# A change to a kernel

A Trainium2 kernel in raw Bass. Each change is traced through the code before it is run; then its result is given, and at the end why.

## The inputs

From the reference program:

~~~python
kernel_name = 'mk_adj_preln_d4_adj_r2_3e9f16'
~~~

The reference program's inputs, by name, type and shape:

~~~text
x: float32 [128, 128, 256]
adj: int32 [128, 128]
L0_gnn_W_heads: float32 [4, 256, 256]
L0_gnn_a_heads: float32 [4, 512]
L0_gnn_W_out: float32 [1024, 256]
L0_gnn_a_out: float32 [512]
L0_gnn_w1: float32 [256, 256]
L0_gnn_b1: float32 [256]
L0_gnn_w2: float32 [256, 256]
L0_gnn_b2: float32 [256]
L0_gnn_ln_gamma: float32 [256]
L0_gnn_ln_beta: float32 [256]
L1_gnn_Wq: float32 [256, 256]
L1_gnn_bq: float32 [256]
L1_gnn_Wk: float32 [256, 256]
L1_gnn_bk: float32 [256]
L1_gnn_Wv: float32 [256, 256]
L1_gnn_bv: float32 [256]
L1_gnn_Wo: float32 [256, 256]
L1_gnn_bo: float32 [256]
L2_gnn_W: float32 [256, 512]
L2_gnn_b: float32 [256]
L3_gnn_W: float32 [256, 128]
L3_gnn_a: float32 [2, 128, 1]
~~~

## The kernel

This version passes the check below. Parts that the changes do not touch are left out, as marked.

~~~python
import concourse.bass as bass
from concourse import mybir
from contextlib import ExitStack
ALU = mybir.AluOpType
ACT = mybir.ActivationFunctionType
AX = mybir.AxisListType
F32 = mybir.dt.float32
BF16 = mybir.dt.bfloat16
F32R = mybir.dt.float32r
I32 = mybir.dt.int32
EPS = 1e-5
MASKED = -1e11
SLOPE_L0 = 0.01
SLOPE_L3 = 0.2
HEADS_L1 = 8
# ... lines 16 to 35 stand in the diff
A_max A_exp A_recip A_norm A_pT A_attn
# ... lines 37 to 43 stand in the diff
E_stats3 E_moments3 E_var3 E_rstd3 E_z3 E_zT3 E_hT3 E_h E_hc E_fhi E_frest E_fmid E_fcopy E_fT E_fTc E_s E_slope E_leaky E_max E_exp E_recip E_pT E_attn
E_o E_left E_right
""".split()
def gnn_stack(nc, x, adj, w_heads, a_heads, w_out, a_out, w1, b1, w2, b2, gamma, beta,
              wqT, bq, wkT, bk, wvT, bv, woT, bo, wijT, b_l2, w_l3, a_l3, out):
    GRAPHS, N, D = x.shape
    P = 128
    assert N == P and D == 2 * P
    K = D // P
    H0 = w_heads.shape[0]
    HD = H0 * D
    KH = HD // P
    DH = D // HEADS_L1
    HPC = P // DH
    F3 = w_l3.shape[1]
    SCALE = float(DH) ** -0.5
    with ExitStack() as ctx:
        def sb(name, shape, dt=F32):
            return ctx.enter_context(nc.sbuf_tensor(name, shape, dt))
        def ps(name, shape):
            return ctx.enter_context(nc.psum_tensor(name, shape, F32))
        def sem(name):
            return ctx.enter_context(nc.semaphore(name))
        ident = sb("ident", [P, P])
# ... lines 68 to 74 stand in the diff
        mask = sb("mask", [P, P], BF16)
        deg = sb("deg", [P, 1])
        minus_half = sb("minus_half", [P, 1])
        eps = sb("eps", [P, 1])
        zeros = sb("zeros", [P, 2 * H0])
        wh_w = sb("wh_w", [P, K, H0, D])
        wa_w = sb("wa_w", [P, K, P])
        a0_b = sb("a0_b", [P, H0, 2 * D])
        wout_w = sb("wout_w", [P, KH, D + 2])
        aout_b = sb("aout_b", [P, 2 * D])
        w1_w = sb("w1_w", [P, K, D])
        w2_w = sb("w2_w", [P, K, D])
# ... lines 87 to 92 left out
        wv_w = sb("wv_w", [P, K, D])
        wo_w = sb("wo_w", [P, K, D])
        bq_c = sb("bq_c", [P, K])
        bk_c = sb("bk_c", [P, K])
        bv_b = sb("bv_b", [P, D])
        bo_b = sb("bo_b", [P, D])
        wij_w = sb("wij_w", [P, K, 2 * D])
        bl2_b = sb("bl2_b", [P, D])
        w3_w = sb("w3_w", [P, K, F3 + 2])
        a3_b = sb("a3_b", [P, 2 * F3])
        deg_bl2 = sb("deg_bl2", [P, D])
        products = sb("products", [P, D])
        def high_low(name, shape):
            return sb(name + "_high", shape, F32R), sb(name + "_low", shape, F32R)
# ... lines 107 to 112 stand in the diff
        A_st, A_mv, A_ve, A_rs = sb("A_st", [P, 6]), sb("A_mv", [P, 2]), sb("A_ve", [P, 1]), sb("A_rs", [P, 1])
        A_z, A_hT = sb("A_z_t", [P, D]), sb("A_hT_t", [P, D])
        A_hl = high_low("A_hT", [P, D])
        A_f = sb("A_f_t", [P, 2 * H0])
        A_f3, A_frest = sb("A_f3", [P, 3 * 2 * H0], BF16), sb("A_frest_t", [P, 2 * H0])
        A_fT = sb("A_fT_t", [P, P], BF16)
        A_l = sb("A_l", [P, H0, P])
        A_m, A_sum, A_rec = sb("A_m", [P, H0]), sb("A_sum_t", [P, H0]), sb("A_rec", [P, H0])
        whs = sb("whs", [P, H0, D])
        attnT = sb("attnT", [P, H0, P])
        B_e = sb("B_e", [P, HD])
        B_hl = high_low("B_h", [P, HD])
        wh2 = sb("wh2", [P, D + 2])
        C_f3, C_frest, C_fT = sb("C_f3", [P, 3 * 2], BF16), sb("C_frest_t", [P, 2]), sb("C_fT_t", [P, P], BF16)
        C_l, C_aT = sb("C_l", [P, P]), sb("C_aT", [P, P])
        C_m, C_sum, C_rec = sb("C_m", [P, 1]), sb("C_sum", [P, 1]), sb("C_rec", [P, 1])
        C_e, C_h, C_hb, C_hT, C_hid = (sb(n, [P, D]) for n in ("C_e", "C_h_t", "C_hb_t", "C_hT_t", "C_hid_t"))
        C_hl = high_low("C_hid", [P, D])
        C_y, C_g = sb("C_y_t", [P, D]), sb("C_g_t", [P, D])
# ... lines 132 to 139 stand in the diff
        F_m, F_rec = sb("F_m", [P, HEADS_L1]), sb("F_rec", [P, HEADS_L1])
        F_o = sb("F_o_t", [P, D])
        F_hl = high_low("F_oT", [P, D])
        E_st, E_mv, E_ve, E_rs = sb("E_st", [P, 6]), sb("E_mv", [P, 2]), sb("E_ve", [P, 1]), sb("E_rs", [P, 1])
        E_z, E_hT = sb("E_z_t", [P, D]), sb("E_hT_t", [P, D])
        E_hl = high_low("E_h", [P, D])
        E_ahl = high_low("E_ah", [P, 2 * D])
        E_h = sb("E_h_t", [P, F3 + 2])
        E_f3, E_frest, E_fT = sb("E_f3", [P, 3 * 2], BF16), sb("E_frest_t", [P, 2]), sb("E_fT_t", [P, P], BF16)
        E_l, E_aT = sb("E_l", [P, P]), sb("E_aT", [P, P])
        E_m, E_sum, E_rec = sb("E_m_t", [P, 1]), sb("E_sum", [P, 1]), sb("E_rec", [P, 1])
        pA = ps("pA", [P, 2, 512])
        pB = ps("pB", [P, 2, 512])
        pC = ps("pC", [P, 512])
        pF = ps("pF", [P, 2, 512])
        pE = ps("pE", [P, 512])
        S = {name: sem(name) for name in STEP_SEMAPHORES}
        weights_loaded = sem("weights_loaded")
        zeroed = sem("zeroed")
        consts_built = sem("consts_built")
# ... lines 160 to 168 left out
        def done(eng, name, g):
            eng.wait_ge(S[name], g + 1)
        def done_apart(eng, name, g):
            eng.wait_ge(consts_built, BUILT)
            done(eng, name, g)
        def done_before(eng, name, g):
            if not (isinstance(g, int) and g == 0):
                eng.wait_ge(S[name], g)
        def done_in_round(eng, name, chain, g, back=0):
# ... lines 178 to 192 left out
        small_loads = [
            (b1_c[:, :], b1),
            (bq_c[:, :], bq),
            (bk_c[:, :], bk),
# ... lines 197 to 202 left out
            (aout_b[:, :], a_out.partition_broadcast(P)),
            (a3_b[:, :], a_l3.rearrange("t f one -> (t f one)").partition_broadcast(P)),
            (a0_b[:, :, :].rearrange("p h d -> p (h d)"), a_heads.rearrange("h d -> (h d)").partition_broadcast(P)),
        ]
        loads = [(adj_i[:, :], adj)]
        loads += [(wh_w[:, c, :, :], w_heads[:, c * P:(c + 1) * P, :].rearrange("h p d -> p h d")) for c in range(K)]
        loads += [(wout_w[:, :, 0:D], w_out.rearrange("(k p) d -> p k d", p=P)),
# ... lines 210 to 217 stand in the diff
        def _(sp):
            for dst, src in loads:
                sp.dma_start(dst, src).then_inc(weights_loaded, 16)
            def load(g, freed):
                if freed:
                    sp.wait_ge(stored, 16 * (g - SLOTS + 1))
                if not (isinstance(g, int) and g == 0):
                    sp.wait_ge(x_loaded, 16 * g)
                sp.dma_start(slot(g), x[g]).then_inc(x_loaded, 16)
            def store(g):
                done(sp, "E_left", g)
                done(sp, "E_right", g)
# ... lines 230 to 234 left out
                load(g + SLOTS, freed=True)
            for g in range(GRAPHS - SLOTS, GRAPHS):
                sp.wait_ge(stored, 16 * g)
                store(g)
            sp.wait_ge(stored, 16 * GRAPHS)
        @block.gpsimd
        def _(pool):
# ... lines 242 to 248 stand in the diff
            for t in (A_fT, C_fT, E_fT):
                pool.memset(t[:, :], 0.0).then_inc(zeroed, 1)
            pool.memset(wa_w[:, :, :], 0.0).then_inc(zeroed, 1)
            pool.memset(D_v[:, :, :], 1.0).then_inc(zeroed, 1)
# ... lines 253 to 264 stand in the diff
                                       base=-part * logits, pattern=[[-1, logits], [0, P]], channel_multiplier=1)\
                        .then_inc(consts_built, 1)
                    built += 1
                    pool.wait_ge(consts_built, built)
            assert built == BUILT
            pool.wait_ge(weights_loaded, LOADED)
            def rstd(chain, suffix, mv, ve, rs):
                def step(g):
                    done(pool, chain + "_moments" + suffix, g)
                    pool.tensor_tensor(ve[:, :], mv[:, 1:2], eps[:, :], ALU.add).then_inc(S[chain + "_var" + suffix], 1)
# ... lines 275 to 278 left out
            def split_in_three(chain, after, f, f3, rest):
# ... lines 280 to 282 left out
                def step(g):
                    done(pool, after, g)
                    pool.tensor_tensor(f3[:, 0:n], f, zero, ALU.add).then_inc(signal("_fhi"), 1)
                    done(pool, chain + "_fhi", g)
                    pool.tensor_tensor(rest[:, :], f, f3[:, 0:n], ALU.subtract).then_inc(signal("_frest"), 1)
                    done(pool, chain + "_frest", g)
                    pool.tensor_tensor(f3[:, n:2 * n], rest[:, :], zero, ALU.add).then_inc(signal("_fmid"), 1)
# ... lines 290 to 293 left out
            def low_part(after, signal, hl, x, cols):
                def step(g):
                    done(pool, after, g)
                    pool.tensor_tensor(hl[1][:, cols], x[:, cols], hl[0][:, cols].bitcast(F32), ALU.subtract)\
                        .then_inc(S[signal], 1)
                return step
            def C_xb(g):
                done(pool, "A_z", g)
                pool.tensor_tensor(slot(g), slot(g), beta_b[:, :], ALU.add).then_inc(S["C_xb"], 1)
            def C_hb_step(g):
                done(pool, "C_h", g)
                pool.tensor_tensor(C_hb[:, :], C_h[:, :], b2_b[:, :], ALU.add).then_inc(S["C_hb"], 1)
            def D_xb(g):
                done(pool, "D_z", g)
                pool.tensor_tensor(slot(g), slot(g), bo_b[:, :], ALU.add).then_inc(S["D_xb"], 1)
            def E_xb(g):
                done(pool, "E_z", g)
                pool.tensor_tensor(slot(g), slot(g), deg_bl2[:, :], ALU.add).then_inc(S["E_xb"], 1)
            def E_right(g):
                done(pool, "E_hc", g)
                done(pool, "E_z3", g)
                right = xs[:, g % SLOTS, F3:D]
                pool.tensor_tensor(right, right, E_h[:, 0:F3], ALU.add).then_inc(S["E_right"], 1)
            rounds(pool, POOL_ORDER, {
                "A_rstd": rstd("A", "", A_mv, A_ve, A_rs), "C_rstd": rstd("C", "", C_mv, C_ve, C_rs),
                "D_rstd": rstd("D", "", D_mv, D_ve, D_rs), "E_rstd": rstd("E", "", E_mv, E_ve, E_rs),
                "E_rstd3": rstd("E", "3", E_mv, E_ve, E_rs),
                "A_fcopy": split_in_three("A", "A_fc", A_f[:, :], A_f3, A_frest),
                "C_fcopy": split_in_three("C", "B_whc", wh2[:, D:D + 2], C_f3, C_frest),
                "E_fcopy": split_in_three("E", "E_hc", E_h[:, F3:F3 + 2], E_f3, E_frest),
# ... lines 324 to 329 stand in the diff
        def _(act):
            for dst, src in small_loads:
                act.dma_start(dst, src).then_inc(weights_loaded, 16)
            act.wait_ge(weights_loaded, LOADED)
            act.wait_ge(bq_scaled, 1)
            def relu_copy(after, signal, dst, src):
                def step(g):
                    done(act, after, g)
                    act.activation(dst, src, ACT.Relu).then_inc(S[signal], 1)
                return step
            def copy(after, signal, dst, src):
                def step(g):
                    done(act, after, g)
                    act.activation(dst, src, ACT.Copy).then_inc(S[signal], 1)
                return step
            def A_whc_hi(g):
                done(act, "A_wh_hi", g)
                done_before(act, "B_o", g)
                act.activation(whs[:, 2:4, :].rearrange("p h d -> p (h d)"), pA[:, 1, :], ACT.Copy).then_inc(S["A_whc_hi"], 1)
            def A_whc_lo(g):
                done(act, "A_wh_lo", g)
                act.activation(whs[:, 0:2, :].rearrange("p h d -> p (h d)"), pA[:, 0, :], ACT.Copy).then_inc(S["A_whc_lo"], 1)
            def A_slope(g):
                done(act, "A_s", g)
                act.activation(A_l[:, :, :].rearrange("p h m -> p (h m)"), pA[:, 0, :], ACT.Copy, scale=SLOPE_L0)\
                   .then_inc(S["A_slope"], 1)
            def A_exp(g):
                done(act, "A_max", g)
                for h in range(H0):
                    last = act.activation(A_l[:, h, :], A_l[:, h, :], ACT.Exp, bias=A_m[:, h:h + 1],
                                          accum_out=A_sum[:, h:h + 1])
                last.then_inc(S["A_exp"], 1)
            def A_attn(g):
                done(act, "A_pT", g)
                done_before(act, "B_o", g)
                act.activation(attnT[:, :, :].rearrange("p h m -> p (h m)"), pA[:, 1, :], ACT.Copy).then_inc(S["A_attn"], 1)
            def B_exp(g):
# ... lines 367 to 370 left out
                act.activation(B_e[:, :], B_e[:, :], ACT.Exp, scale=-1.0).then_inc(S["B_exp"], 1)
            def B_whc(g):
                done(act, "B_wh", g)
                done_before(act, "C_o", g)
                act.activation(wh2[:, :], pB[:, 0, 0:D + 2], ACT.Copy).then_inc(S["B_whc"], 1)
            def slope(chain, dst, src, alpha):
                def step(g):
                    done(act, chain + "_s", g)
                    act.activation(dst, src, ACT.Copy, scale=alpha).then_inc(S[chain + "_slope"], 1)
                return step
            def exp_and_sum(chain, t, minus_max, total):
                def step(g):
                    done(act, chain + "_max", g)
                    act.activation(t[:, :], t[:, :], ACT.Exp, bias=minus_max[:, :], accum_out=total[:, :])\
                       .then_inc(S[chain + "_exp"], 1)
                return step
            def C_oexp(g):
                done(act, "C_o", g)
                done(act, "C_recip", g)
                act.activation(C_e[:, :], pC[:, 0:D], ACT.Exp, scale=C_rec[:, :]).then_inc(S["C_oexp"], 1)
            def C_hidc(g):
# ... lines 392 to 404 stand in the diff
                    last = act.activation(F_s[:, h, :], pF[:, h // HPC, (h % HPC) * P:(h % HPC + 1) * P], ACT.Exp,
                                          bias=F_m[:, h:h + 1])
                last.then_inc(S["F_exp"], 1)
            def E_hc(g):
                done(act, "E_h", g)
                done_before(act, "E_right", g)
                act.activation(E_h[:, :], pE[:, 0:F3 + 2], ACT.Copy).then_inc(S["E_hc"], 1)
            rounds(act, ACT_ORDER, {
                "A_hT": relu_copy("A_zT", "A_hT", A_hT[:, :], pA[:, 0, 0:D]),
                "A_whc_hi": A_whc_hi, "A_whc_lo": A_whc_lo, "A_slope": A_slope, "A_exp": A_exp, "A_attn": A_attn,
                "A_fc": copy("A_f", "A_fc", A_f[:, :], pA[:, 0, 0:2 * H0]),
                "A_high": copy("A_hT", "A_high", A_hl[0][:, :], A_hT[:, :]),
                "B_exp": B_exp, "B_high": copy("B_h", "B_high", B_hl[0][:, :], B_e[:, :]), "B_whc": B_whc,
                "C_slope": slope("C", C_l[:, :], pC[:, 0:P], SLOPE_L0),
                "C_exp": exp_and_sum("C", C_l, C_m, C_sum),
                "C_attn": copy("C_pT", "C_attn", C_aT[:, :], pC[:, P:2 * P]),
                "C_oexp": C_oexp,
# ... lines 422 to 428 stand in the diff
                "E_high": relu_copy("E_z", "E_high", E_hl[0][:, :], E_z[:, :]),
                "E_ahhigh": copy("E_ah", "E_ahhigh", E_ahl[0][:, :], pE[:, :]),
                "E_hT3": relu_copy("E_zT3", "E_hT3", E_hT[:, :], pE[:, D:2 * D]),
                "E_hc": E_hc,
                "E_slope": slope("E", E_l[:, :], pE[:, 384:512], SLOPE_L3),
                "E_exp": exp_and_sum("E", E_l, E_m, E_sum),
                "E_attn": copy("E_pT", "E_attn", E_aT[:, :], pE[:, 256:384]),
            })
        @block.vector
        def _(dve):
            dve.wait_ge(weights_loaded, LOADED)
            dve.wait_ge(consts_built, BUILT)
            dve.tensor_copy(adj_f[:, :], adj_i[:, :]).then_inc(adj_ready, 1)
            dve.wait_ge(adj_ready, 1)
            dve.tensor_reduce(deg[:, :], adj_f[:, :], AX.X, ALU.add).then_inc(dve_setup, 1)
            dve.tensor_scalar(products[:, 0:P], adj_f[:, :], 0.0, -1.0, ALU.is_gt, ALU.add).then_inc(deg_ready, 1)
            dve.wait_ge(deg_ready, 1)
            dve.tensor_scalar(mask[:, :], products[:, 0:P], -MASKED, None, ALU.mult).then_inc(dve_setup, 1)
            dve.tensor_copy(ident_bf[:, :], ident[:, :]).then_inc(dve_setup, 1)
            dve.tensor_scalar(bq_c[:, :], bq_c[:, :], SCALE, None, ALU.mult).then_inc(bq_scaled, 1)
            dve.wait_ge(dve_setup, 3)
            dve.tensor_scalar(deg_bl2[:, :], bl2_b[:, :], deg[:, 0:1], None, ALU.mult).then_inc(dve_setup, 1)
            dve.tensor_scalar(adj_deg[:, P:2 * P], ident[:, :], deg[:, 0:1], None, ALU.mult).then_inc(dve_setup, 1)
            count = 5
            dots = [(wh_w[:, c, h, :], a0_b[:, h, t * D:(t + 1) * D], wa_w[:, c, t * H0 + h:t * H0 + h + 1])
                    for c in range(K) for h in range(H0) for t in range(2)]
            dots += [(wout_w[:, c, 0:D], aout_b[:, t * D:(t + 1) * D], wout_w[:, c, D + t:D + t + 1])
                     for c in range(KH) for t in range(2)]
            dots += [(w3_w[:, c, 0:F3], a3_b[:, t * F3:(t + 1) * F3], w3_w[:, c, F3 + t:F3 + t + 1])
                     for c in range(K) for t in range(2)]
            for w, a, dot in dots:
                dve.tensor_tensor_reduce(products[:, 0:a.shape[1]], w, a, 1.0, 0.0, ALU.mult, ALU.add, dot)\
                   .then_inc(dve_setup, 1)
                count += 1
                dve.wait_ge(dve_setup, count)
# ... lines 464 to 470 stand in the diff
                dve.tensor_copy(flat(high), flat(w)).then_inc(dve_setup, 1)
                count += 1
            dve.wait_ge(dve_setup, count)
            for w, (high, low) in splits:
                dve.tensor_tensor(flat(low), flat(w), flat(high).bitcast(F32), ALU.subtract).then_inc(dve_setup, 1)
                count += 1
            assert count == DVE_SETUP
            def stats(chain, suffix, x, st, after):
                def step(g):
                    dve.wait_ge(consts_built, BUILT)
# ... lines 481 to 488 left out
            def normalise(chain, suffix, z, mv, rs):
                def step(g):
                    done(dve, chain + "_rstd" + suffix, g)
                    dve.tensor_scalar(z[:, :], slot(g), mv[:, 0:1], rs[:, 0:1], ALU.subtract, ALU.mult)\
                       .then_inc(S[chain + "_z" + suffix], 1)
                return step
            def copy(after, signal, dst, src):
                def step(g):
                    done(dve, after, g)
                    dve.tensor_copy(dst, src).then_inc(S[signal], 1)
                return step
            def low_part(after, signal, hl, x, cols):
                def step(g):
                    done(dve, after, g)
                    dve.tensor_tensor(hl[1][:, cols], x[:, cols], hl[0][:, cols].bitcast(F32), ALU.subtract)\
                       .then_inc(S[signal], 1)
                return step
            def A_leaky(g):
                done(dve, "A_slope", g)
                flat = A_l[:, :, :].rearrange("p h m -> p (h m)")
                dve.tensor_tensor(flat, pA[:, 0, :], flat, ALU.max).then_inc(S["A_leaky"], 1)
            def A_max(g):
                done(dve, "A_leaky", g)
                dve.tensor_reduce(A_m[:, :], A_l[:, :, :], AX.X, ALU.max, negate=True).then_inc(S["A_max"], 1)
            def A_norm(g):
                done(dve, "A_recip", g)
                dve.tensor_tensor(A_l[:, :, :], A_l[:, :, :], A_rec[:, :].unsqueeze(2).to_broadcast([P, H0, P]), ALU.mult)\
                   .then_inc(S["A_norm"], 1)
            def B_h(g):
                done(dve, "B_exp", g)
                dve.scalar_tensor_tensor(out=B_e[:, :], in0=B_e[:, :], scalar=-1.0,
                                         in1=pB[:, :, :].rearrange("p b n -> p (b n)"),
                                         op0=ALU.add, op1=ALU.max).then_inc(S["B_h"], 1)
# ... lines 522 to 536 left out
            def C_min(g):
                done(dve, "C_oexp", g)
                dve.tensor_scalar(C_e[:, :], C_e[:, :], 1.0, -1.0, ALU.min, ALU.add).then_inc(S["C_min"], 1)
            def C_h_step(g):
                done(dve, "C_min", g)
                done_before(dve, "C_hb", g)
                dve.scalar_tensor_tensor(out=C_h[:, :], in0=pC[:, 0:D], scalar=C_rec[:, :], in1=C_e[:, :],
                                         op0=ALU.mult, op1=ALU.max).then_inc(S["C_h"], 1)
            def C_y_step(g):
                done(dve, "C_ffn", g)
                done(dve, "C_hb", g)
                dve.tensor_tensor(C_y[:, :], pC[:, D:2 * D], C_hb[:, :], ALU.add).then_inc(S["C_y"], 1)
            def C_g_step(g):
                done(dve, "C_moments", g)
                dve.scalar_tensor_tensor(out=C_g[:, :], in0=C_y[:, :], scalar=C_mv[:, 0:1], in1=gamma_b[:, :],
                                         op0=ALU.subtract, op1=ALU.mult).then_inc(S["C_g"], 1)
            def C_x1(g):
                done(dve, "C_g", g)
                done(dve, "C_rstd", g)
# ... lines 556 to 570 stand in the diff
                heads = lambda t: t.rearrange("p (h d) -> p h d", h=HEADS_L1)
                dve.tensor_tensor(D_v[:, 0:HEADS_L1, 0:DH], heads(pB[:, 1, D:2 * D]), heads(bv_b[:, :]), ALU.add)\
                   .then_inc(S["D_vc"], 1)
            def F_max(g):
                done(dve, "F_s", g)
                s = pF[:, :, :].rearrange("p b (h n) -> p (b h) n", n=P)
                dve.tensor_reduce(F_m[:, :], s, AX.X, ALU.max, negate=True).then_inc(S["F_max"], 1)
            def F_recip(g):
                done(dve, "F_o", g)
                o = pF[:, :, :].rearrange("p b (h d) -> p (b h) d", d=P)
                dve.reciprocal(F_rec[:, :].unsqueeze(2), o[:, :, DH:DH + 1]).then_inc(S["F_recip"], 1)
            def F_on(g):
                done(dve, "F_recip", g)
                o = pF[:, :, :].rearrange("p b (h d) -> p (b h) d", d=P)
                dve.tensor_tensor(F_o[:, :].rearrange("p (h d) -> p h d", h=HEADS_L1), o[:, :, 0:DH],
                                  F_rec[:, :].unsqueeze(2).to_broadcast([P, HEADS_L1, DH]), ALU.mult)\
                   .then_inc(S["F_on"], 1)
            def F_x2(g):
                done(dve, "F_out", g)
                done(dve, "D_xb", g)
                dve.tensor_tensor(slot(g), pF[:, 1, D:2 * D], slot(g), ALU.add).then_inc(S["F_x2"], 1)
            def E_low_step(g):
                done(dve, "E_high", g)
                dve.scalar_tensor_tensor(out=E_hl[1][:, :], in0=E_z[:, :], scalar=0.0, in1=E_hl[0][:, :].bitcast(F32),
                                         op0=ALU.max, op1=ALU.subtract).then_inc(S["E_low"], 1)
            def E_x3(g):
                done(dve, "E_m", g)
                done(dve, "E_xb", g)
                dve.tensor_tensor(slot(g), pE[:, 0:D], slot(g), ALU.add).then_inc(S["E_x3"], 1)
            def E_left(g):
                done(dve, "E_o", g)
                done(dve, "E_recip", g)
                left = xs[:, g % SLOTS, 0:F3]
                dve.scalar_tensor_tensor(out=left, in0=pE[:, 384:512], scalar=E_rec[:, :], in1=left,
                                         op0=ALU.mult, op1=ALU.add).then_inc(S["E_left"], 1)
            rounds(dve, DVE_ORDER, {
                "A_stats": stats("A", "", slot, A_st, lambda g: dve.wait_ge(x_loaded, 16 * (g + 1))),
                "A_moments": moments("A", "", A_st, A_mv), "A_z": normalise("A", "", A_z, A_mv, A_rs),
                "A_fTc": copy("A_fT", "A_fTc", A_fT[0:3 * 2 * H0, :], pA[0:3 * 2 * H0, 1, 0:P // 2].bitcast(BF16)),
                "A_leaky": A_leaky, "A_max": A_max, "A_recip": recip("A", A_rec, A_sum), "A_norm": A_norm,
                "B_h": B_h, "B_low": low_part("B_high", "B_low", B_hl, B_e, slice(0, HD // 2)),
                "C_fTc": copy("C_fT", "C_fTc", C_fT[0:6, :], pC[0:6, D:D + P // 2].bitcast(BF16)),
                "C_leaky": leaky("C", C_l, pC[:, 0:P]), "C_max": minus_max("C", C_m, C_l),
                "C_recip": recip("C", C_rec, C_sum), "C_min": C_min, "C_h": C_h_step, "C_y": C_y_step,
                "C_stats": stats("C", "", lambda g: C_y[:, :], C_st, lambda g: done(dve, "C_y", g)),
# ... lines 616 to 622 stand in the diff
                "E_low": E_low_step, "E_ahlow": low_part("E_ahhigh", "E_ahlow", E_ahl, pE, slice(0, 2 * D)),
                "E_x3": E_x3,
                "E_stats3": stats("E", "3", slot, E_st, lambda g: done(dve, "E_x3", g)),
                "E_moments3": moments("E", "3", E_st, E_mv), "E_z3": normalise("E", "3", E_z, E_mv, E_rs),
                "E_fTc": copy("E_fT", "E_fTc", E_fT[0:6, :], pE[0:6, 256:256 + P // 2].bitcast(BF16)),
                "E_leaky": leaky("E", E_l, pE[:, 384:512]), "E_max": minus_max("E", E_m, E_l),
                "E_recip": recip("E", E_rec, E_sum), "E_left": E_left,
            })
        @block.tensor
        def _(pe):
            pe.wait_ge(consts_built, BUILT)
# ... lines 634 to 636 left out
            pe.wait_ge(dve_setup, DVE_SETUP)
            def transposes(dst, src, n):
                for j in range(n):
                    last = pe.transpose(dst[:, j * P:(j + 1) * P], src[:, j * P:(j + 1) * P], ident[:, :])
                return last
            def add_mask(dst, heads):
                m = mask[:, :] if heads == 1 else mask[:, :].unsqueeze(1).to_broadcast([P, heads, P])
                pe.matmul(dst, ident_bf[:, :], m, start=True, stop=False)
            def project(dst, hT, w):
# ... lines 646 to 657 stand in the diff
                                            w_hl[0][:, k, :], w_hl[1][:, k, :]) for k in range(K)])
            def A_zT(g):
                done(pe, "A_z", g)
                done_before(pe, "A_attn", g)
                transposes(pA[:, 0, :], A_z, K).then_inc(S["A_zT"], 1)
            def A_f(g):
                done(pe, "A_hT", g)
                project(pA[:, 0, 0:P], A_hT, wa_w).then_inc(S["A_f"], 1)
            def A_wh_hi(g):
                done(pe, "A_low", g)
                wh = [w[:, :, 2:4, :].rearrange("p k h d -> p k (h d)") for w in wh_hl]
                split_project(pA[:, 1, :], A_hl, wh).then_inc(S["A_wh_hi"], 1)
            def A_wh_lo(g):
                done(pe, "A_fc", g)
                wh = [w[:, :, 0:2, :].rearrange("p k h d -> p k (h d)") for w in wh_hl]
                split_project(pA[:, 0, :], A_hl, wh).then_inc(S["A_wh_lo"], 1)
            def logits_transposed(dst, f3):
                n = f3.shape[1]
                return pe.transpose(dst[0:n, 0:P // 2].bitcast(BF16), f3[:, :], ident_bf[:, :])
            def A_fT_step(g):
                done(pe, "A_fcopy", g)
                done(pe, "A_whc_hi", g)
                logits_transposed(pA[:, 1, :], A_f3).then_inc(S["A_fT"], 1)
            def A_s(g):
# ... lines 682 to 685 left out
                for h in range(H0):
                    last = pe.matmul(pA[:, 0, h * P:(h + 1) * P], pick0[:, H0 + h, :], A_fT[:, :],
                                     start=False, stop=(h == H0 - 1))
                last.then_inc(S["A_s"], 1)
            def A_pT(g):
                done(pe, "A_norm", g)
                transposes(pA[:, 1, :], A_l[:, :, :].rearrange("p h m -> p (h m)"), H0).then_inc(S["A_pT"], 1)
            def B_o(g):
# ... lines 694 to 696 left out
                for k in range(KH):
                    h, c = k // K, k % K
                    last = pe.matmul(pB[:, k // 4, (k % 4) * P:(k % 4 + 1) * P], whs[:, h, c * P:(c + 1) * P],
                                     attnT[:, h, :], start=True, stop=True)
                last.then_inc(S["B_o"], 1)
            def B_wh(part):
                def step(g):
# ... lines 704 to 707 left out
                    for k in range(part * KH // 4, (part + 1) * KH // 4):
                        high, low = (t[:, k * P:(k + 1) * P] for t in B_hl)
                        for i, (a, w) in enumerate(((high, wout_hl[0]), (high, wout_hl[1]), (low, wout_hl[0]))):
                            last = pe.matmul(pB[:, 0, 0:D + 2], a, w[:, k, :],
                                             start=(k == 0 and i == 0), stop=(k == KH - 1 and i == 2))
                    if part == 3:
                        last.then_inc(S["B_wh"], 1)
                return step
            def C_fT_step(g):
                done(pe, "C_fcopy", g)
                done_before(pe, "C_y", g)
                logits_transposed(pC[:, D:2 * D], C_f3).then_inc(S["C_fT"], 1)
            def one_head(dst, fT, signal):
                add_mask(dst, 1)
                pe.matmul(dst, fT[:, :], pick[:, 0, :], start=False, stop=False)
                pe.matmul(dst, pick[:, 1, :], fT[:, :], start=False, stop=True).then_inc(S[signal], 1)
            def C_s(g):
                done(pe, "C_fTc", g)
                one_head(pC[:, 0:P], C_fT, "C_s")
            def C_pT(g):
                done(pe, "C_exp", g)
                pe.transpose(pC[:, P:2 * P], C_l[:, :], ident[:, :]).then_inc(S["C_pT"], 1)
            def C_o(g):
                done(pe, "C_attn", g)
                pe.matmul(pC[:, 0:D], C_aT[:, :], wh2[:, 0:D], start=True, stop=True).then_inc(S["C_o"], 1)
            def C_hT_step(g):
                done(pe, "C_h", g)
                transposes(pC[:, D:2 * D], C_h, K).then_inc(S["C_hT"], 1)
            def transposed_product(dst, w, hT):
                for c in range(K):
                    for k in range(K):
                        last = pe.matmul(dst[:, c * P:(c + 1) * P], w[:, k, c * P:(c + 1) * P], hT[:, k * P:(k + 1) * P],
                                         start=(k == 0), stop=(k == K - 1))
                return last
            def C_hid_step(g):
                done(pe, "C_hTc", g)
                transposed_product(pC[:, 0:D], w1_w, C_hT).then_inc(S["C_hid"], 1)
            def C_ffn(g):
                done(pe, "C_low", g)
                split_project(pC[:, D:2 * D], C_hl, w2_hl).then_inc(S["C_ffn"], 1)
            def D_zT(g):
                done(pe, "D_z", g)
                done_in_round(pe, "B_h", "D", g)
                transposes(pB[:, 1, :], D_z, K).then_inc(S["D_zT"], 1)
            def D_q_step(g):
                done(pe, "D_kc", g)
                done(pe, "D_vc", g)
                transposed_product(pB[:, 1, 0:D], wq_w, D_hT).then_inc(S["D_q"], 1)
            def D_k_step(g):
# ... lines 757 to 772 stand in the diff
            def F_pT_step(g):
                done(pe, "F_exp", g)
                transposes(pF[:, :, :].rearrange("p b n -> p (b n)"), F_s[:, :, :].rearrange("p h m -> p (h m)"), HEADS_L1)\
                    .then_inc(S["F_pT"], 1)
            def F_o_step(c):
                def step(g):
                    if c == 0:
                        done(pe, "D_vc", g)
                        done(pe, "F_pTc", g)
                    v = D_v[:, :, :].rearrange("p h d -> p (h d)")
                    for h in range(c * HPC, (c + 1) * HPC):
                        last = pe.matmul(pF[:, c, (h % HPC) * P:(h % HPC + 1) * P], F_pT[:, h, :],
                                         v[:, h * (DH + 1):h * (DH + 1) + P], start=True, stop=True)
                    if c == K - 1:
                        last.then_inc(S["F_o"], 1)
                return step
            def F_oT_step(g):
                done(pe, "F_on", g)
                transposes(pF[:, 1, :], F_o, K).then_inc(S["F_oT"], 1)
            def F_out(g):
                done(pe, "F_low", g)
                split_project(pF[:, 1, D:2 * D], F_hl, wo_hl).then_inc(S["F_out"], 1)
            def E_ah(g):
                done(pe, "E_low", g)
                done_before(pe, "E_left", g)
                for c in range(K):
                    for i, h in enumerate(E_hl):
                        last = pe.matmul(pE[:, c * D:(c + 1) * D], h[:, c * P:(c + 1) * P], adj_deg[:, :],
                                         start=(i == 0), stop=(i == 1))
                last.then_inc(S["E_ah"], 1)
            def E_m(g):
                done(pe, "E_ahlow", g)
                split_product(pE[:, 0:D], [(*(t[:, c * D + side * P:c * D + (side + 1) * P] for t in E_ahl),
                                            *(w[:, c, (1 - side) * D:(2 - side) * D] for w in wij_hl))
                                           for c in range(K) for side in range(2)]).then_inc(S["E_m"], 1)
            def E_zT3(g):
                done(pe, "E_z3", g)
                transposes(pE[:, D:2 * D], E_z, K).then_inc(S["E_zT3"], 1)
            def E_h_step(g):
                done(pe, "E_hT3", g)
                project(pE[:, 0:F3 + 2], E_hT, w3_w).then_inc(S["E_h"], 1)
            def E_fT_step(g):
                done(pe, "E_fcopy", g)
                logits_transposed(pE[:, 256:384], E_f3).then_inc(S["E_fT"], 1)
            def E_s(g):
                done(pe, "E_fTc", g)
                one_head(pE[:, 384:512], E_fT, "E_s")
            def E_pT(g):
                done(pe, "E_exp", g)
                pe.transpose(pE[:, 256:384], E_l[:, :], ident[:, :]).then_inc(S["E_pT"], 1)
            def E_o(g):
                done(pe, "E_attn", g)
                pe.matmul(pE[:, 384:512], E_aT[:, :], E_h[:, 0:F3], start=True, stop=True).then_inc(S["E_o"], 1)
# ... lines 826 to 869 left out
~~~

## The check

Each version is built for the chip and then run in the instruction-level simulator with its race detector on. The run must end, and the outputs must be finite and agree with the reference within bounds. A version can fail by a data race, a semaphore race, a deadlock, NaN or inf, wrong values, a read of memory that it has not written, or a refusal by the build. The simulator fills memory that was never written with NaN and refuses most reads of bytes that still belong to an earlier tile. The race detector takes semaphore waits and drains, with what follows from them, as order. Queue order serves between TensorE's matmuls and transposes, except in the row-tile case below; on another engine it does not order a compute instruction's write after an earlier compute instruction's read, whatever the distance. It also counts as data races, when nothing orders them, two engines on one PSUM bank and 32-partition quadrant, reads included; two matmuls from different row tiles of one tiling mode into one bank and quadrant; and two Pool instructions in which different Q7 cores both read or both write the same 16 partitions, the cores being counted from each operand's start partition. A wait on an engine's compute instruction covers its earlier compute instructions. Most reads of SBUF or PSUM bytes last written under another tensor's name are refused, padding included.

## Change 1, to the kernel above

~~~diff
--- before.py
+++ after.py
@@ -16,20 +16,21 @@
 SLOTS = 8
 CHAINS = "ABCDFE"
 PE_ORDER = """
-F_s.0 C_fT F_s C_s A_zT B_o A_f E_ah A_wh_hi F_pT E_m C_pT A_wh_lo F_o.0 A_fT C_o D_zT A_s E_zT3 F_o E_h C_hT
-D_k.0 C_hid E_fT D_kv B_wh.0 F_oT E_s B_wh.1 A_pT C_ffn D_q B_wh.2 E_pT F_out B_wh E_o
+F_s.0 B_o F_s E_ah C_fT A_zT C_s A_f D_zT A_wh_hi A_wh_lo C_pT E_m A_fT F_pT A_s C_o F_o.0 E_zT3 D_k.0 E_h
+C_hT F_o D_kv C_hid E_fT A_pT D_q F_oT E_s B_wh.0 C_ffn B_wh.1 F_out E_pT B_wh.2 E_o B_wh
 """.split()
 ACT_ORDER = """
-E_high A_hT C_slope A_high F_exp E_ahhigh C_exp A_fc B_exp F_pTc C_attn A_whc_hi A_whc_lo B_high C_oexp
-A_slope E_hT3 D_hT E_hc C_hTc A_exp C_hidc C_high E_slope F_high E_exp D_qc A_attn E_attn B_whc
+E_high B_exp A_hT A_high E_ahhigh C_slope A_fc B_high C_exp F_exp C_attn A_whc_hi A_whc_lo D_hT F_pTc A_slope
+C_oexp E_hT3 D_high A_exp E_hc C_hTc D_kc C_hidc C_high E_slope F_high A_attn D_qc E_exp D_qhigh E_attn B_whc
 """.split()
 DVE_ORDER = """
-E_stats A_stats E_moments A_moments D_stats C_fTc A_z D_moments E_z F_max E_low C_leaky C_max D_z E_ahlow
-C_recip E_x3 E_stats3 B_h E_moments3 A_fTc E_z3 B_low C_min C_h A_leaky A_max F_recip F_on E_fTc A_recip
-A_norm D_kc E_leaky D_vc F_low E_max C_y C_stats C_moments C_g C_x1 F_x2 E_recip E_left
+E_stats D_stats A_stats D_moments E_moments A_moments E_z D_z E_low A_z F_max C_fTc B_h C_leaky C_max C_recip
+E_ahlow A_fTc E_x3 E_stats3 E_moments3 E_z3 A_leaky C_min A_max C_h B_low A_recip F_recip A_norm F_on D_vc
+E_fTc D_khigh D_klow E_leaky F_low E_max C_y C_stats C_moments F_x2 E_recip C_g E_left C_x1
 """.split()
 POOL_ORDER = """
-C_fcopy A_rstd E_rstd A_low D_rstd E_xb A_fcopy E_rstd3 E_fcopy D_xb C_hb C_xb C_low B_low2 C_rstd E_right
+E_rstd D_rstd A_rstd C_fcopy A_low E_xb A_fcopy E_rstd3 C_xb D_xb D_low E_fcopy C_hb C_low B_low2 E_right
+D_qlow C_rstd
 """.split()
 STEP_SEMAPHORES = """
 A_stats A_moments A_var A_rstd A_z A_zT A_hT A_high A_low A_f A_fc A_fhi A_frest A_fmid A_fcopy A_wh_hi A_wh_lo A_whc_hi A_whc_lo A_fT A_fTc A_s A_slope A_leaky
@@ -37,7 +38,7 @@
 B_o B_neg B_exp B_h B_high B_low B_low2 B_wh B_whc
 C_fhi C_frest C_fmid C_fcopy C_fT C_fTc C_s C_slope C_leaky C_max C_exp C_recip C_pT C_attn C_o C_oexp C_min C_h C_hb C_hT C_hTc C_hid C_hidc C_high C_low C_ffn C_y
 C_stats C_moments C_var C_rstd C_xb C_g C_x1
-D_stats D_moments D_var D_rstd D_z D_xb D_zT D_hT D_q D_kv D_qc D_kc D_vc
+D_stats D_moments D_var D_rstd D_z D_xb D_zT D_hT D_high D_low D_kv D_kc D_khigh D_klow D_vc D_q D_qc D_qhigh D_qlow
 F_s F_max F_exp F_pT F_pTc
 F_o F_recip F_on F_oT F_high F_low F_out F_x2
 E_stats E_moments E_var E_rstd E_z E_high E_low E_xb E_ah E_ahhigh E_ahlow E_m E_x3
@@ -68,7 +69,6 @@
         ident_bf = sb("ident_bf", [P, P], BF16)
         pick0 = sb("pick0", [P, 2 * H0, P], BF16)
         pick = sb("pick", [P, 2, P], BF16)
-        head_of = sb("head_of", [P, HPC])
         adj_i = sb("adj_i", [P, P], I32)
         adj_f = sb("adj_f", [P, P])
         adj_deg = sb("adj_deg", [P, 2 * P], F32R)
@@ -107,6 +107,7 @@
         wh_hl = high_low("wh", [P, K, H0, D])
         wout_hl = high_low("wout", [P, KH, D + 2])
         w2_hl = high_low("w2", [P, K, D])
+        wv_hl = high_low("wv", [P, K, D])
         wo_hl = high_low("wo", [P, K, D])
         wij_hl = high_low("wij", [P, K, 2 * D])
         xs = sb("xs", [P, SLOTS, D])
@@ -132,8 +133,10 @@
         C_st, C_mv, C_ve, C_rs = sb("C_st", [P, 6]), sb("C_mv", [P, 2]), sb("C_ve", [P, 1]), sb("C_rs", [P, 1])
         D_st, D_mv, D_ve, D_rs = sb("D_st", [P, 6]), sb("D_mv", [P, 2]), sb("D_ve", [P, 1]), sb("D_rs", [P, 1])
         D_z, D_hT = sb("D_z_t", [P, D]), sb("D_hT_t", [P, D])
-        D_q = sb("D_q_t", [P, K, P])
-        D_k = sb("D_k_t", [P, K, HPC, P])
+        D_hl = high_low("D_hT", [P, D])
+        D_q, D_k = sb("D_q_t", [P, D]), sb("D_k_t", [P, K, P])
+        D_qhl = high_low("D_q", [P, D])
+        D_khl = high_low("D_k", [P, K, HPC, P])
         D_v = sb("D_v_t", [P, HEADS_L1 + P // (DH + 1), DH + 1])
         F_s = sb("F_s_t", [P, HEADS_L1, P])
         F_pT = sb("F_pT_t", [P, HEADS_L1, P])
@@ -210,8 +213,8 @@
                   (w3_w[:, :, 0:F3], w_l3.rearrange("(k p) d -> p k d", p=P))]
         loads += [(t[:, :, :], w.rearrange("(k p) d -> p k d", p=P))
                   for t, w in ((w1_w, w1), (w2_w, w2), (wq_w, wqT), (wk_w, wkT), (wv_w, wvT), (wo_w, woT), (wij_w, wijT))]
-        ZEROED, BUILT = 12, 9
-        DVE_SETUP = 6 + 2 * (K * H0 + KH + K) + 2 * 5
+        ZEROED, BUILT = 13, 7
+        DVE_SETUP = 6 + 2 * (K * H0 + KH + K) + 2 * 6
         LOADED = 16 * (len(loads) + len(small_loads))
         block = ctx.enter_context(nc.Block())
         @block.sync
@@ -242,7 +245,8 @@
             pool.memset(ident[:, :], 0.0).then_inc(zeroed, 1)
             pool.memset(pick0[:, :, :], 0.0).then_inc(zeroed, 1)
             pool.memset(pick[:, :, :], 0.0).then_inc(zeroed, 1)
-            pool.memset(head_of[:, :], 1.0).then_inc(zeroed, 1)
+            for t in D_khl:
+                pool.memset(t[:, :, :, :], 0.0).then_inc(zeroed, 1)
             pool.memset(minus_half[:, :], -0.5).then_inc(zeroed, 1)
             pool.memset(eps[:, :], EPS).then_inc(zeroed, 1)
             pool.memset(zeros[:, :], 0.0).then_inc(zeroed, 1)
@@ -253,12 +257,7 @@
             pool.wait_ge(zeroed, ZEROED)
             pool.affine_select(out=ident[:, :], in_=ident[:, :], compare_op=ALU.not_equal, fill=1.0, base=0,
                                pattern=[[-1, P]], channel_multiplier=1).then_inc(consts_built, 1)
-            pool.affine_select(out=head_of[:, :], in_=head_of[:, :], compare_op=ALU.is_ge, fill=0.0, base=0,
-                               pattern=[[-DH, HPC]], channel_multiplier=1).then_inc(consts_built, 1)
-            pool.wait_ge(consts_built, 2)
-            pool.affine_select(out=head_of[:, :], in_=head_of[:, :], compare_op=ALU.is_ge, fill=0.0, base=DH - 1,
-                               pattern=[[DH, HPC]], channel_multiplier=-1).then_inc(consts_built, 1)
-            built = 3
+            built = 1
             for t, logits in ((pick0, 2 * H0), (pick, 2)):
                 for part in range(3):
                     pool.affine_select(out=t[:, :, :], in_=t[:, :, :], compare_op=ALU.not_equal, fill=1.0,
@@ -324,6 +323,8 @@
                 "A_low": low_part("A_high", "A_low", A_hl, A_hT, slice(0, D)),
                 "B_low2": low_part("B_high", "B_low2", B_hl, B_e, slice(HD // 2, HD)),
                 "C_low": low_part("C_high", "C_low", C_hl, C_hid, slice(0, D)),
+                "D_low": low_part("D_high", "D_low", D_hl, D_hT, slice(0, D)),
+                "D_qlow": low_part("D_qhigh", "D_qlow", D_qhl, D_q, slice(0, D)),
                 "C_xb": C_xb, "C_hb": C_hb_step, "D_xb": D_xb, "E_xb": E_xb, "E_right": E_right,
             })
         @block.scalar
@@ -392,13 +393,23 @@
                 done(act, "C_hid", g)
                 act.activation(C_hid[:, 0:P], pC[:, 0:P], ACT.Relu, bias=b1_c[:, 0:1])
                 act.activation(C_hid[:, P:D], pC[:, P:D], ACT.Relu, bias=b1_c[:, 1:2]).then_inc(S["C_hidc"], 1)
+            def D_kc(g):
+                done(act, "D_kv", g)
+                done_before(act, "D_klow", g)
+                for c in range(K):
+                    last = act.activation(D_k[:, c, :], pB[:, 1, c * P:(c + 1) * P], ACT.Identity, bias=bk_c[:, c:c + 1])
+                last.then_inc(S["D_kc"], 1)
             def D_qc(g):
                 done(act, "D_q", g)
-                done_before(act, "F_s", g)
+                done_before(act, "D_qlow", g)
                 for c in range(K):
-                    last = act.activation(D_q[:, c, :], pB[:, 1, c * P:(c + 1) * P], ACT.Identity,
+                    last = act.activation(D_q[:, c * P:(c + 1) * P], pB[:, 1, c * P:(c + 1) * P], ACT.Identity,
                                           bias=bq_c[:, c:c + 1], scale=SCALE)
                 last.then_inc(S["D_qc"], 1)
+            def D_qhigh(g):
+                done(act, "D_qc", g)
+                done_before(act, "F_s", g)
+                act.activation(D_qhl[0][:, :], D_q[:, :], ACT.Copy).then_inc(S["D_qhigh"], 1)
             def F_exp(g):
                 done(act, "F_max", g)
                 for h in range(HEADS_L1):
@@ -422,7 +433,8 @@
                 "C_hTc": copy("C_hT", "C_hTc", C_hT[:, :], pC[:, D:2 * D]),
                 "C_hidc": C_hidc, "C_high": copy("C_hidc", "C_high", C_hl[0][:, :], C_hid[:, :]),
                 "D_hT": relu_copy("D_zT", "D_hT", D_hT[:, :], pB[:, 1, 0:D]),
-                "D_qc": D_qc, "F_exp": F_exp,
+                "D_high": copy("D_hT", "D_high", D_hl[0][:, :], D_hT[:, :]),
+                "D_kc": D_kc, "D_qc": D_qc, "D_qhigh": D_qhigh, "F_exp": F_exp,
                 "F_pTc": copy("F_pT", "F_pTc", F_pT[:, :, :].rearrange("p h n -> p (h n)"),
                               pF[:, :, :].rearrange("p b n -> p (b n)")),
                 "F_high": copy("F_oT", "F_high", F_hl[0][:, :], pF[:, 1, 0:D]),
@@ -464,7 +476,7 @@
             dve.wait_ge(adjT_done, 1)
             dve.tensor_copy(adj_deg[:, 0:P], pA[:, 0, 0:P]).then_inc(dve_setup, 1)
             count += 1
-            splits = [(wh_w, wh_hl), (wout_w, wout_hl), (w2_w, w2_hl), (wo_w, wo_hl), (wij_w, wij_hl)]
+            splits = [(wh_w, wh_hl), (wout_w, wout_hl), (w2_w, w2_hl), (wv_w, wv_hl), (wo_w, wo_hl), (wij_w, wij_hl)]
             flat = lambda t: t[:, :, :, :].rearrange("p k h d -> p (k h d)") if len(t.shape) == 4 \
                 else t[:, :, :].rearrange("p k d -> p (k d)")
             for w, (high, low) in splits:
@@ -556,15 +568,20 @@
                 done(dve, "C_xb", g)
                 dve.scalar_tensor_tensor(out=slot(g), in0=C_g[:, :], scalar=C_rs[:, 0:1], in1=slot(g),
                                          op0=ALU.mult, op1=ALU.add).then_inc(S["C_x1"], 1)
-            def D_kc(g):
-                done(dve, "D_kv", g)
+            def own_block(t, h):
+                return t[h * DH:(h + 1) * DH, :, h, :]
+            def D_khigh(g):
+                done(dve, "D_kc", g)
                 done_before(dve, "F_s", g)
-                for c in range(K):
-                    src = pB[:, 1, c * P:(c + 1) * P].unsqueeze(1).to_broadcast([P, HPC, P])
-                    own = head_of[:, :].unsqueeze(2).to_broadcast([P, HPC, P])
-                    last = dve.scalar_tensor_tensor(out=D_k[:, c, :, :], in0=src, scalar=bk_c[:, c:c + 1], in1=own,
-                                                    op0=ALU.add, op1=ALU.mult)
-                last.then_inc(S["D_kc"], 1)
+                for h in range(HPC):
+                    last = dve.tensor_copy(own_block(D_khl[0], h), D_k[h * DH:(h + 1) * DH, :, :])
+                last.then_inc(S["D_khigh"], 1)
+            def D_klow(g):
+                done(dve, "D_khigh", g)
+                for h in range(HPC):
+                    last = dve.tensor_tensor(own_block(D_khl[1], h), D_k[h * DH:(h + 1) * DH, :, :],
+                                             own_block(D_khl[0], h).bitcast(F32), ALU.subtract)
+                last.then_inc(S["D_klow"], 1)
             def D_vc(g):
                 done(dve, "D_kv", g)
                 done_before(dve, "F_o", g)
@@ -616,7 +633,7 @@
                 "C_moments": moments("C", "", C_st, C_mv), "C_g": C_g_step, "C_x1": C_x1,
                 "D_stats": stats("D", "", slot, D_st, lambda g: done(dve, "C_x1", g)),
                 "D_moments": moments("D", "", D_st, D_mv), "D_z": normalise("D", "", D_z, D_mv, D_rs),
-                "D_kc": D_kc, "D_vc": D_vc, "F_max": F_max, "F_recip": F_recip, "F_on": F_on,
+                "D_khigh": D_khigh, "D_klow": D_klow, "D_vc": D_vc, "F_max": F_max, "F_recip": F_recip, "F_on": F_on,
                 "F_low": low_part("F_high", "F_low", F_hl, pF[:, 1, :], slice(0, D)), "F_x2": F_x2,
                 "E_stats": stats("E", "", slot, E_st, lambda g: done(dve, "F_x2", g)),
                 "E_moments": moments("E", "", E_st, E_mv), "E_z": normalise("E", "", E_z, E_mv, E_rs),
@@ -646,12 +663,12 @@
                 for k in range(K):
                     last = pe.matmul(dst, hT[:, k * P:(k + 1) * P], w[:, k, :], start=(k == 0), stop=(k == K - 1))
                 return last
-            def split_product(dst, parts):
+            def split_product(dst, parts, opens=True):
                 terms = []
                 for a_high, a_low, b_high, b_low in parts:
                     terms += [(a_high, b_high), (a_high, b_low), (a_low, b_high)]
                 for i, (a, b) in enumerate(terms):
-                    last = pe.matmul(dst, a, b, start=(i == 0), stop=(i == len(terms) - 1))
+                    last = pe.matmul(dst, a, b, start=(opens and i == 0), stop=(i == len(terms) - 1))
                 return last
             def split_project(dst, hl, w_hl):
                 return split_product(dst, [(hl[0][:, k * P:(k + 1) * P], hl[1][:, k * P:(k + 1) * P],
@@ -757,16 +774,18 @@
                 done(pe, "D_hT", g)
                 transposed_product(pB[:, 1, 0:D], wk_w, D_hT)
             def D_v_step(g):
-                project(pB[:, 1, D:2 * D], D_hT, wv_w).then_inc(S["D_kv"], 1)
+                done(pe, "D_low", g)
+                split_project(pB[:, 1, D:2 * D], D_hl, wv_hl).then_inc(S["D_kv"], 1)
             def F_s_step(c):
                 def step(g):
                     if c == 0:
-                        done(pe, "D_qc", g)
-                        done(pe, "D_kc", g)
+                        done(pe, "D_klow", g)
+                        done(pe, "D_qlow", g)
                         done_before(pe, "F_x2", g)
                     add_mask(pF[:, c, :].rearrange("p (h m) -> p h m", h=HPC), HPC)
-                    last = pe.matmul(pF[:, c, :], D_q[:, c, :], D_k[:, c, :, :].rearrange("p h m -> p (h m)"),
-                                     start=False, stop=True)
+                    q_high, q_low = (t[:, c * P:(c + 1) * P] for t in D_qhl)
+                    k_high, k_low = (t[:, c, :, :].rearrange("p h m -> p (h m)") for t in D_khl)
+                    last = split_product(pF[:, c, :], [(q_high, q_low, k_high, k_low)], opens=False)
                     if c == K - 1:
                         last.then_inc(S["F_s"], 1)
                 return step
~~~

### Trace

1. Hunks, in order.
 - Order lists: all four rewritten; D_high, D_low, D_khigh, D_klow, D_qhigh and D_qlow enter, and D_kc moves from DVE to ACT.
 - Semaphores: the same six new names.
 - SBUF: head_of goes; wv_hl, D_hl, D_qhl and D_khl come; D_q and D_k are reshaped.
 - Constants: ZEROED 13, BUILT 7, DVE_SETUP with 2 * 6.
 - Pool: two F32R memsets replace one, two affine_selects go with their wait, and two low parts are added.
 - ACT: D_kc reads pB bank 1; D_qc writes a flat D_q; D_qhigh and D_high are added.
 - DVE: wv joins splits; D_khigh and D_klow work on 32-partition blocks.
 - PE: split_product gains `opens`; D_v_step and F_s_step use split operands in pB bank 1 and pF.

2. Counts. ZEROED was 12; minus one head_of memset plus two D_khl memsets gives 13. BUILT was 3 + 6 = 9; now `built = 1` plus six picks gives 7. Six splits give twelve increments, matching 2 * 6. The removed `wait_ge(consts_built, 2)` guarded only the second in-place head_of select. The first pick0 select follows the ident select on a different tensor, and the loop then waits for 2, 3, up to 7. The counts agree.

3. Space. With D = 256, DH = 32 and HPC = 4, growth is wv_hl 4096 + D_hl 2048 + D_qhl 2048 + D_khl 8192 + D_k 1024 - old D_k 4096 - head_of 16 = 13296 bytes. The printed tensors, plus the weights visible by use, come to about 197 KB per partition, against roughly 208 KiB (212992 bytes) usable. The margin is above 10 KiB.

4. Are the off-diagonal blocks of D_khl ever unwritten? `pool.memset(t[:, :, :, :], 0.0)` covers both tensors before ZEROED, and consts_built follows ZEROED. DVE waits for BUILT before its block writes. own_block for h = 0, 1, 2, 3 writes partitions 0:32, 32:64, 64:96, 96:128 at head h, shape [32, 2, 128], equal to `D_k[h * DH:(h + 1) * DH, :, :]`. Both SBUF inputs of D_klow start in one quadrant. Heads stay separated by zeros, as head_of did.

5. Accumulation in F_s. add_mask issues start=True over pF[:, c, :], 512 columns. Three F32R products follow with opens=False and the last one stops. No second start clears the mask. Contraction is over 128 partitions, with 128 stationary columns and 512 moving. The values are high*high + high*low + low*high, a close approximation of the fp32 product.

6. Reuse of D buffers. D_high(g+1) follows D_hT(g+1), which waits for D_zT(g+1); PE issues that after D_kv(g), whose matmuls waited for D_low(g). So both D_hl halves are free, and D_hT too, since PE issues D_zT(g+1) after D_q(g) as well, which also reads D_hT. D_kc(g) waits for D_klow(g-1). D_qc(g) waits for D_qlow(g-1), which itself waited for D_qhigh(g-1). D_qhigh and D_khigh wait for F_s(g-1), and the low parts follow them. These orders hold.

7. Can the new lists lock up? PE reaches D_kv after F_o; it needs D_low, hence ACT D_high, which stands after E_hT3, and E_hT3 needs E_zT3, earlier on PE. Pool has C_xb and D_xb before D_low; they need A_z and D_z, early on DVE. D_q needs ACT D_kc and DVE D_vc. D_vc stands after F_on and A_norm, which need F_o and A_exp, both available earlier. A_pT precedes D_q and needs A_norm. ACT A_attn precedes D_qc and needs A_pT. PE C_hT needs C_h, whose predecessors A_leaky and A_max need A_s, earlier on PE. B_h needs B_exp, hence B_o, second on PE. No cycle is found in the printed waits.

8. D_kc has changed engine; what else touches its PSUM bank? pB is [P, 2, 512] in fp32, so each second index is exactly one 2 KiB bank. ACT runs `act.activation(D_k[:, c, :], pB[:, 1, c * P:(c + 1) * P], ...)`: columns 0:128, then 128:256, of bank 1, on all four quadrants. DVE runs D_vc, reading `heads(pB[:, 1, D:2 * D])`, columns 256:512 of the same bank, also on all quadrants. The Trainium skill's page on PSUM states that two engines on one bank and quadrant collide even when both read and their columns differ; the check counts this too.

9. Does a wait order the two reads? D_kc waits for `D_kv` at g+1 and `D_klow` at g. D_vc waits for `D_kv` at g+1 and, through done_before, `F_o` at g. Both are released by the same PE increment. For g = 0 the done_before waits vanish and only D_kv >= 1 remains for each; for g = 5 D_kc adds D_klow >= 5 and D_vc adds F_o >= 5, both about earlier graphs; the last graph is the same in form.

10. Could earlier entries in the queues supply the order indirectly? On DVE the entries before D_vc are A_recip, F_recip, A_norm and F_on; the latest ACT event they need is A_exp. ACT's list has `A_exp E_hc C_hTc D_kc`, so A_exp comes before D_kc and does not cover it. Before that, C_min needs C_oexp and B_low needs B_high, both earlier still. DVE waits for D_kc only in D_khigh, two entries after D_vc. In the other direction, ACT's entries up to D_kc need PE events C_hT, E_h and D_kv, none of which waits for D_vc(g). PE's D_q waits for both, which protects the later write but leaves the two reads free against each other. In the old version both reads were on DVE, so no pair of engines existed.

11. Two of the other ACT/DVE pairs on bank 1: D_hT reads before D_k.0 writes, by `done(pe, "D_hT", g)`, and D_qc reads after D_q, which waited for D_kc and D_vc. Those close. The body of rounds is left out; nothing printed gives it ordering between engines beyond the step waits.

12. Weighing: counts, space, masks, buffer reuse and progress all hold. The remaining fault is the unordered ACT D_kc read against the DVE D_vc read in pB bank 1, present for every graph from the first. The forecast is a reported PSUM bank conflict, so a data race.

Verdict before the run: it fails with a data race (chance of passing: 5 in 100).

### Result

The version was refused by the build.

~~~text
AssertionError: memset: ap has dtype dt.float32r, which MEMSET cannot write (the compiler back end fails NEFF generation with NCC_IXCG864, an ISA check); memset a float32 bitcast of the access pattern instead, ap.bitcast(dt.float32), which fills it with the constant's float32 bits (a float32r matmul truncates the low 12 mantissa bits of whatever the tile holds)
  line 886, in kernel: gnn_stack(nc, *args, out)
  line 243, in gnn_stack: @block.gpsimd
  line 249, in _: pool.memset(t[:, :, :, :], 0.0).then_inc(zeroed, 1)
~~~

## Trying a fix

The build refuses the operand of `pool.memset(t[:, :, :, :], 0.0)`, line 249 of the kernel under the `@block.gpsimd` block of line 243. Its `t` runs over `D_khl`, which `high_low` allocates as F32R; the message says MEMSET cannot write float32r. The change added this loop for the off-diagonal zeros, so a repair can fill the same bytes through the float32 view that the message names. The other printed memsets name no F32R tensor. Behind it stands the fault of trace steps 8 to 10: ACT `D_kc` and DVE `D_vc` both read `pB` bank 1 on all quadrants after `D_kv`, unordered. One read must wait for the other. `D_vc` is the place: DVE needs `D_kc` two entries later anyway, while the reverse would hold ACT back behind `F_on`.

~~~diff
--- before.py
+++ after.py
@@ -247,5 +247,5 @@
             pool.memset(pick[:, :, :], 0.0).then_inc(zeroed, 1)
             for t in D_khl:
-                pool.memset(t[:, :, :, :], 0.0).then_inc(zeroed, 1)
+                pool.memset(t[:, :, :, :].bitcast(F32), 0.0).then_inc(zeroed, 1)
             pool.memset(minus_half[:, :], -0.5).then_inc(zeroed, 1)
             pool.memset(eps[:, :], EPS).then_inc(zeroed, 1)
@@ -585,4 +585,5 @@
             def D_vc(g):
                 done(dve, "D_kv", g)
+                done(dve, "D_kc", g)
                 done_before(dve, "F_o", g)
                 heads = lambda t: t.rearrange("p (h d) -> p h d", h=HEADS_L1)
~~~

The float32 view covers the same bytes and zero has the same bits, so ZEROED stays 13. The new wait puts the DVE read after the ACT read in every graph. It closes no cycle: the ACT entries up to `D_kc` need no DVE entry of that round from `D_vc` on, and `D_klow` is of the earlier graph. Remaining risks are the space total, another refusal by the build, and unprinted waits that the rewritten orders lean on; a pass is likelier. Chance of passing: 82 in 100.

The patched version passed the check.

The run confirms that both edits together pass; neither was tested alone, nor was the patched version run on a chip. The patch cures both faults: the float32 view still zeroes the bytes, and the new wait puts the DVE read after the ACT read. It gives up the overlap of those two reads. The kept `D_kv` wait in `D_vc` adds no order, since `D_kc` has already waited for it.

## Why change 1 failed

The rule of the refusal comes from the message: MEMSET may not write through a float32r access pattern, whatever waits stand around it. Before the change no printed memset met it. The removed one filled `head_of`, which was F32 by default, and the zeros in `D_k` came from a multiplication by `head_of`, not from a memset.

The second rule is in the Trainium skill's page on PSUM and in the check: two engines may not be in one bank and quadrant at once, reads included. Before the change both reads of `pB` bank 1 stood on DVE, so no second engine took part.

On a chip. The build refuses this version, so no program exists and nothing reaches a chip.

The trace in hindsight. Step 4 went wrong. It says "`pool.memset(t[:, :, :, :], 0.0)` covers both tensors" and settles coverage and order, but not whether MEMSET may write the tile's dtype. Step 1 had itself noted "two F32R memsets". Printed evidence pointed at the gap: `high_low` names F32R, no other printed memset has an F32R output, and the printed writes into F32R tiles are `tensor_copy`, `tensor_tensor`, `tensor_scalar`, `scalar_tensor_tensor` and `activation`.

Step 3's "about 197 KB" is given without a sum; the printed allocations, with the left-out ones sized from their use, come to about that, and its growth of 13296 bytes recounts exactly.

Steps 8 to 10 hold: no printed wait orders the two reads of bank 1. No run reported that fault, since the build stopped first and the patched version already had the wait. Step 12 went wrong with step 4: it names the bank conflict as the one remaining fault and forecasts a data race, but the refusal of the memset comes first.

To carry over. When a change adds a memset of a tile from a helper such as `high_low`, look up the dtype the helper gives it: this build refuses a memset whose access pattern is float32r, whatever the ordering around it.
